# A change to a kernel

A Trainium2 kernel in raw Bass. Each change is traced through the code before it is run; then its result is given, and at the end why.

## The inputs

The reference program's inputs, by name, type and shape:

~~~text
x: float32 [1250, 768]
src: int32 [41250]
dst: int32 [41250]
L0_gnn_Wsrc: float32 [2, 768, 768]
L0_gnn_bsrc: float32 [2, 768]
L0_gnn_Wdst: float32 [2, 768, 768]
L0_gnn_bdst: float32 [2, 768]
L0_gnn_attn: float32 [2, 8, 96]
L0_gnn_ln_w: float32 [2, 768]
L0_gnn_ln_b: float32 [2, 768]
L0_gnn_on_w: float32 [768]
L0_gnn_on_b: float32 [768]
L0_mix_W_qkv: float32 [768, 2304]
L0_mix_b_qkv: float32 [2304]
L0_mix_W_out: float32 [768, 768]
L0_mix_b_out: float32 [768]
L0_ffn_in_weight: float32 [384, 768]
L0_ffn_in_bias: float32 [384]
L0_ffn_out_weight: float32 [384, 768]
~~~

## The kernel

This version passes the check below. Parts that the changes do not touch are left out, as marked.

~~~python
from contextlib import ExitStack, contextmanager
import concourse.bass as bass
from concourse import mybir
F32, BF16, I32 = mybir.dt.float32, mybir.dt.bfloat16, mybir.dt.int32
ALU, ACT, AX = mybir.AluOpType, mybir.ActivationFunctionType, mybir.AxisListType
P = 128
N, D, E = 1250, 768, 41250
LAYERS, H = 2, 8
HD = D // H
NT = -(-N // P)
FULL = N // P
LAST = N - FULL * P
KC = D // P
HALF = D // 2
HK = P // H
HW = HD + 1
QUAD = 4
HX = HD + QUAD
TX = H * HX
HM = 4
HH = H // HM
G = 4
ME = G * P
TILE_BITS = 7
UNROLL = 4
S = 32
QS = P // S
QS_BITS = 2
NS = NT * QS
TILES = (E + NS * (P - 1)) // P
NM = -(-TILES // G)
COLS = -(-NM * G // P)
SLOTS = COLS * P
NMX = SLOTS // G
SPLIT = 3
SP_ROWS = SPLIT * S
THIRD, THIRD_BITS = 171, 9
BANK = 512
# ... lines 39 to 46 left out
HC = HID // P
EP, ER = 125, E // 125
RAW = -(-E // ME) * ME
assert RAW <= E + ME and EP * ER == E and KC * HK == HD and 2 * MIX_D == P and 1 << TILE_BITS == P and all(p * THIRD >> THIRD_BITS == p // SPLIT for p in range(P)) and NMX * G == SLOTS
class Link:
    def __init__(self, engine, sem, at=0):
        self.engine, self.sem, self.at = engine, sem, at
    def __call__(self, instruction):
        self.at = self.at + 1
        instruction.then_inc(self.sem, 1)
        self.engine.wait_ge(self.sem, self.at)
def allocator(nc, ctx):
    def sb(name, shape, dtype=F32):
        return ctx.enter_context(nc.sbuf_tensor(name, shape, dtype))
# ... lines 61 to 64 left out
        sems = [ctx.enter_context(nc.semaphore(name)) for name in names]
# ... lines 66 to 72 left out
    sems = [ctx.enter_context(nc.semaphore(name)) for name in names]
# ... lines 74 to 82 left out
    def __init__(self, sb, name, sems, count=NT):
# ... lines 84 to 116 left out
        for _ in range(ROOT_STEPS):
# ... lines 118 to 135 left out
def sort_edges(src, dst, nc, iota_p, src_pad, dst_pad, unsorted, src_raw, dst_raw, **_):
    C = RAW // ME
    with nc.If(nc.values_load(unsorted[0:1, 0:1], min_val=0, max_val=E) > 0):
        with ExitStack() as ctx:
            sb = allocator(nc, ctx)
            fill = sb("so_fill", [1, RAW - E], I32)
            zeros = sb("so_zeros", [1, RAW - E], I32)
            node = sb("so_node", [P, NT])
            row_i, row, junk = sb("so_row_i", [P, ME], I32), sb("so_row", [P, ME]), sb("so_junk", [P, ME])
# ... lines 145 to 147 left out
            place = sb("so_place", [P, G], I32)
            ends = [sb(f"so_ends{k}", [P, G], I32) for k in range(2)]
            ps = ctx.enter_context(nc.psum_tensor("so_ps", [P, G], F32))
            made, raw_stored, row_loaded, row_free, order, ready, placed, place_ready, ends_loaded, place_seen = ctx.enter_context(signals(
# ... lines 152 to 155 left out
            with nc.Block() as block:
# ... lines 157 to 197 left out
                def _(pe):
                    with pe.Fori(0, C) as c:
                        pe.wait_ge(ready, c + 1)
                        pe.wait_ge(place_ready, c + 1)
                        for j in range(G):
                            for t in range(NT):
                                last = pe.matmul(ps[:, j:j + 1], same[:, t, j * P:(j + 1) * P], ones[:], start=t == 0, stop=t == NT - 1)
# ... lines 205 to 240 left out
        at = j * NM
# ... lines 242 to 246 left out
def persistent(nc, sb):
    def dram(name, shape, dtype=F32):
        return nc.dram_tensor(name, shape, dtype).ap()
    return dict(
        nc=nc,
        ident=sb("ident", [P, P]),
        iota_p=sb("iota_p", [P, 1]),
        node_of=sb("node_of", [P, 1]),
        split_of=sb("split_of", [P, 1]),
        iota_row=sb("iota_row", [P, P]),
        nodes=sb("nodes", [P, NT, D]),
        head_mask=sb("head_mask", [P, H]),
        head_rows=sb("head_rows", [P, P]),
        quarter_mask=sb("quarter_mask", [P, 2, G * HH]),
# ... lines 261 to 263 left out
        block_of=sb("block_of", [1, NM * G], I32),
# ... lines 265 to 279 left out
def by_head(ap):
    return ap.rearrange("p (g h r) -> p h g r", h=H, r=QUAD)
BANKS = 4
# ... lines 283 to 286 left out
JOINED, ALONE = ((0, 1), (2, 3)), (4, 5)
LOOPS = (NM - TAIL) // UNROLL
assert LOOPS * UNROLL + TAIL == NM
def landed(layer, b, rounds):
    return 16 * G * (layer * len(range(b, NM, UNROLL)) + rounds)
def places_of(nc, engine, places, m, macros, count=NS):
    return nc.values_load_multi_w_load_instructions(places[0:1, bass.ds(m * G, macros * G)], engines=(engine,), min_val=0, max_val=count - 1,
                                                    skip_runtime_bounds_check_because="a count of the blocks before the last one, or a spare one")[1]
def macro(i, k):
    return i * UNROLL + k, k % UNROLL, i + k // UNROLL
AT_SIGNALS = ("cleared", "index_ready", "index_seen", "place_ready", "turned_done", "bent", "heads_done", "scanned", "raised", "dropped",
              "turned_back", "weights_ready", "lined_ready", "spread_ready", "totalled", "added", "firsts", "merge_ready", "merged",
              "merge_seen", "joined")
def attend_signals(nc):
    return [nc.alloc_semaphore("at_" + s) for s in (*AT_SIGNALS, *(f"{s}{b}" for s in ("local_loaded", "flags_loaded", "gathered") for b in range(UNROLL)))]
class Ahead:
    def __init__(self, nc, sb):
        self.room = sb("ah_room", [P, 2 * G * TX])
        self.w_src, self.w_loaded = self.room[:, 0:KC * D].rearrange("p (c n) -> p c n", c=KC), nc.alloc_semaphore("ah_w_loaded")
        self.rows = [self.room[:, b * G * TX:(b + 1) * G * TX].rearrange("p (j x) -> p j x", j=G) for b in range(2)]
        self.place = [sb(f"ah_place{b}", [SP_ROWS, ME], BF16) for b in range(2)]
        self.index = [sb(f"ah_index{b}", [P, G], I32) for b in range(UNROLL)]
        self.attn_rows, self.attn_size, self.attn_sign = sb("ah_attn_rows", [KC, P]), sb("ah_attn_size", [P, KC]), sb("ah_attn_sign", [P, KC])
# ... lines 310 to 325 stand in the diff
        rise, drop, first_max = sb("at_rise", [P, 1]), sb("at_drop", [P, G * HH]), sb("at_first_max", [P, 1])
        weight = sb("at_weight", [P, G * H])
        factor = [sb(f"at_factor{b}", [P, G, HH]) for b in range(2)]
        lined = sb("at_lined", [P, G, S])
        spread = sb("at_spread", [P, G, H, S])
        reached, known, apart = sb("at_reached", [P, 1]), sb("at_known", [P, 1]), sb("at_apart", [P, 1])
        cont, single, cont_b, ends = sb("at_cont", [P, 1]), sb("at_single", [P, 1]), ahead.cont_b, ahead.ends
        gap, merge = sb("at_gap", [P, 2, G * HH]), sb("at_merge", [P, G, 2, HH])
        scaled = [[spread[:].rearrange("p j h d -> p (j h d)")[:, (j * HH + k) * HW:(j * HH + k + 1) * HW] for k in range(HH)] for j in range(G - 1)]
        turned = [psum(f"at_turned{c}") for c in range(BANKS)]
        heads = psum("at_heads")
        back = psum("at_back")
        total = [psum(f"at_total{b}") for b in range(2)]
        (cleared, index_ready, index_seen, place_ready, turned_done, bent, heads_done, scanned, raised, dropped, turned_back, weights_ready,
         lined_ready, spread_ready, totalled, added, firsts, merge_ready, merged, merge_seen, joined) = sems[0:len(AT_SIGNALS)]
        local_loaded, flags_loaded, gathered = (
            sems[len(AT_SIGNALS) + k * UNROLL:len(AT_SIGNALS) + (k + 1) * UNROLL] for k in range(3))
        def chunk(b, c):
            return (b * KC + c) % BANKS
# ... lines 345 to 348 left out
        with nc.Block() as block:
            @block.sync
            def _(sp):
                def load_local(m, b):
                    sp.dma_start(place[b][:], local_rows[bass.ds(m, 1)].rearrange("o j e -> o (j e)").broadcast_to([SP_ROWS, ME])).then_inc(local_loaded[b], 16)
                def load_flags(m, b):
                    sp.dma_start(flags[b][:].rearrange("p k e -> p (k e)"),
                                 run_flags[bass.ds(m, 1)].rearrange("o j f -> (o j) f").unsqueeze(1).broadcast_to([G, S, 2 * P])).then_inc(flags_loaded[b], 16)
# ... lines 357 to 394 left out
            def _(act):
# ... lines 396 to 414 left out
                def slot(turn, head, first=False, fresh=False):
                    if turn:
                        bend(turn[0], turn[1], 0, first)
                        bend(turn[0], turn[1], 1, first)
                    if head:
                        drops(head[0], head[1])
                        weights(head[0])
                    if turn:
                        bend(turn[0], turn[1], 2, first)
                        bend(turn[0], turn[1], 3, first)
                        bend(turn[0], turn[1], 4, first)
                    if head:
                        factors(head[0], head[1])
                    if turn:
                        bend(turn[0], turn[1], 5, first)
                act.sem_inc(bent, BANKS)
# ... lines 431 to 442 left out
            def _(pe):
                def turn_chunk(m, b, round, at, c):
                    if c == 0:
                        pe.wait_ge(gathered[b], landed(layer, b, round + 1))
                        pe.wait_ge(place_ready, m + 1)
                    pe.wait_ge(bent, m * KC + (c + 1))
                    for j in range(G):
                        into = turned[chunk(b, c)][:, j * P:(j + 1) * P]
                        pe.matmul(into, dst_rows[:, bass.ds(at[j], 1), c * P:(c + 1) * P].rearrange("p o d -> p (o d)"),
                                  place[b][:, j * P:(j + 1) * P], start=True, stop=False)
# ... lines 453 to 458 stand in the diff
                    for j in range(G):
                        pe.matmul(head_row(j), rows[b][:, j, D + 1::QUAD], ident[:], start=True, stop=False)
                    for c in ALONE:
                        pe.wait_ge(bent, m * KC + (BANKS + c + 1))
                        for j in range(G):
                            pe.matmul(head_row(j), sign_mask[:, c, :], relu[c][:, j * P:(j + 1) * P], start=False, stop=False)
                    for k, (_, c) in enumerate(JOINED):
                        pe.wait_ge(joined, m * len(JOINED) + (k + 1))
                        for j in range(G):
                            last = pe.matmul(head_row(j), sign_mask[:, c, :], relu[c][:, j * P:(j + 1) * P], start=False, stop=c == JOINED[-1][1])
                    last.then_inc(heads_done, 1)
                def turn_back(m):
                    pe.wait_ge(weights_ready, m * EXPS + EXPS)
                    pe.wait_ge(scanned, m * SCANS + (SCANS + 3))
                    pe.transpose(back[:, 0:P], shifted[:], ident[:]).then_inc(turned_back, 1)
                def sum_drops(m):
                    pe.wait_ge(dropped, m + 1)
                    pe.matmul(heads[:, P:P + G * HH], head_rows[:], drop[:], start=True, stop=True).then_inc(turned_back, 1)
                def messages(m, b, pair):
# ... lines 478 to 480 left out
                    for j in (2 * pair, 2 * pair + 1):
                        for h in range(H):
                            last = pe.matmul(part(j)[h % HM * S:(h % HM + 1) * S, h // HM, :], spread[:, j, h, :],
                                             rows[b][:, j, :].rearrange("p (g h r) -> p h g r", h=H, r=QUAD)[:, h], start=True, stop=True)
                    last.then_inc(totalled, 1)
                def slot(turn, head, message):
                    if turn:
                        at = places_of(nc, mybir.EngineType.PE, block_of, turn[0], 1)
                    if message:
                        for pair in range(2):
                            messages(message[0], message[1], pair)
                    if head:
                        sum_heads(head[0], head[1])
                    if turn:
                        for c in range(3):
                            turn_chunk(*turn, at, c)
                    if head:
                        turn_back(head[0])
                    if turn:
                        for c in range(3, 5):
                            turn_chunk(*turn, at, c)
                    if head:
                        sum_drops(head[0])
                    if turn:
# ... lines 505 to 511 stand in the diff
                        slot(macro(i, b + 2), macro(i, b + 1), macro(i, b))
                slot(macro(LOOPS, 2), macro(LOOPS, 1), macro(LOOPS, 0))
                slot(None, macro(LOOPS, 2), macro(LOOPS, 1))
                slot(None, None, macro(LOOPS, 2))
                pe.wait_ge(merge_ready, 1)
                pe.matmul(back[:, 0:2 * G * HH], head_rows[:], gap[:].rearrange("p s k -> p (s k)"), start=True, stop=True).then_inc(merged, 1)
            @block.vector
            def _(dve):
                def build_place(m, b, round):
                    dve.wait_ge(local_loaded[b], 16 * (round + 1))
                    dve.tensor_scalar(place[b][:], place[b][:], split_of[0:SP_ROWS], None, ALU.is_equal).then_inc(place_ready, 1)
# ... lines 523 to 527 left out
                def join(m):
                    for from_, c in JOINED:
                        dve.wait_ge(bent, m * KC + (BANKS + c + 1))
                        dve.scalar_tensor_tensor(relu[c][:], relu[from_][:], pair_sign[:, c:c + 1], relu[c][:], ALU.mult, ALU.add).then_inc(joined, 1)
# ... lines 532 to 540 left out
                def shift(m):
                    dve.wait_ge(scanned, m * SCANS + (SCANS + 2))
                    dve.tensor_tensor(shifted[:], heads[:, 0:P], right[:], ALU.subtract).then_inc(scanned, 1)
# ... lines 544 to 561 left out
                def slot(head, message, after=None, fresh=False, more=False):
                    if message:
                        at = places_of(nc, mybir.EngineType.DVE, sum_of, message[0], 1, NS + G - 1)
                    if head:
                        line_up(head[0], fresh)
                        join(head[0])
                    if message:
                        for j in range(G):
                            add_total(message[0], message[1], j, at)
                    if more:
                        copy_index(message[0] + UNROLL, message[1])
                    if head:
                        scan_left(*head)
                        scan_right(head[0], head[1])
                        shift(head[0])
                        first_maximum(head[0])
                    if after:
                        build_place(*after)
                    if head:
                        spread_out(head[0], head[1])
# ... lines 582 to 628 left out
PARTS = ((0, 3), (3, 3), (6, 4))
# ... lines 630 to 633 left out
def load_and_mix(keep, x, src, dst, W_qkv, b_qkv, nodes_t, kv, wq, q_bias, wq_loaded, q_bias_loaded, nc, nodes, ident, iota_p, node_of, iota_row,
                 row_valid, head_mask, head_rows, quarter_mask, src_pad, dst_pad, unsorted, **_):
    with ExitStack() as ctx:
        sb = allocator(nc, ctx)
# ... lines 638 to 642 left out
        zeros = sb("mx_zeros", [1, ME], I32)
        here_i, next_i = sb("mx_here_i", [EP, ER], I32), sb("mx_next_i", [EP, ER], I32)
        here, after, falls = sb("mx_here", [EP, ER]), sb("mx_after", [EP, ER]), sb("mx_falls", [EP, ER])
        count, ones = sb("mx_count", [EP, 1]), sb("mx_ones", [EP, P])
        shift = sb("mx_shift", [P, NT])
        turned = ctx.enter_context(nc.psum_tensor("mx_turned", [P, 2 * BANK], F32))
        key_ps = ctx.enter_context(nc.psum_tensor("mx_key_ps", [P, 2, BANK], F32))
        value_ps = ctx.enter_context(nc.psum_tensor("mx_value_ps", [P, 2, BANK], F32))
        kv_ps = ctx.enter_context(nc.psum_tensor("mx_kv_ps", [P, 2, BANK], F32))
# ... lines 652 to 661 left out
        with nc.Block() as block:
            @block.sync
            def _(sp):
                def load_x(g):
                    first, last = PARTS[g][0], min(sum(PARTS[g]), FULL)
# ... lines 667 to 739 left out
                def product(t, s, ps, taken, done):
                    if t == 0:
                        pe.wait_ge(w_loaded[s], 16)
                    else:
                        pe.wait_ge(taken, t)
                    for half in range(2):
                        for c in range(KC):
                            last = pe.matmul(ps[:, half, 0:HALF], nodes_t[:, c, t * P:(t + 1) * P], w[s][:, c, half * HALF:(half + 1) * HALF],
                                             start=c == 0, stop=c == KC - 1)
                    last.then_inc(done, 1)
# ... lines 750 to 852 left out
ROWS = 4
def mix_queries_out_and_index(keep, ahead, Wsrc, W_qkv, nodes_t, kv, wq, q_bias, wq_loaded, q_bias_loaded, out_loads, x, dst, w_out, out_bias, offset, out_loaded, mixed_t, x_mix, nc, ident, iota_p, node_of, split_of, iota_row, src_index,
                      dst_local, first_dst, still_first, block_of, sum_of, src_pad, dst_pad, local_rows, global_rows, run_flags, block_list, **_):
    with ExitStack() as ctx:
        sb = allocator(nc, ctx)
# ... lines 858 to 862 left out
        before = sb("ix_before", [1, 1])
# ... lines 864 to 874 left out
        rows_i, rows = (wq[b][:].rearrange("p c n -> p (c n)")[:, 0:COLS * 2 * P].rearrange("p (c k n) -> p c k n", c=COLS, k=2) for b in range(2))
# ... lines 876 to 880 left out
        row, same, near, diff = (sb("ix_" + s, [1, NM, G]) for s in ("row", "same", "near", "diff"))
        spare = sb("ix_spare", [1, G])
        runs = sb("ix_runs", [P, COLS, 2, P], BF16)
        banks = ctx.enter_context(nc.psum_tensor("mx_banks", [P, 8, BANK], F32))
        q_ps, num_ps, den_ps = ([banks[:, 2 * k + b, :] for b in range(2)] for k in range(3))
        out_ps, ps = [banks[:, 6:8, :], banks[:, 0:2, :]], banks[:, 2:5, :]
# ... lines 887 to 896 left out
        gathered = nc.alloc_semaphore("ix_gathered")
# ... lines 898 to 1184 left out
def mix(keep, ahead, sums, Wsrc, x, src, dst, W_qkv, b_qkv, W_out, b_out, on_b, k):
    nc = k["nc"]
    with ExitStack() as ctx:
        sb = allocator(nc, ctx)
# ... lines 1189 to 1195 left out
        w_out, out_bias, offset = sb("mx_wo", [P, KC, D]), sb("mx_bo", [P, D]), sb("mx_offset", [P, D])
# ... lines 1197 to 1202 left out
class RowNorms:
    def __init__(self, nc, sb, name, parts, kinds):
        self.exponent, self.order, self.rooted = sb(name + "_exponent", [P, kinds * max(n for _, n in parts)]), nc.alloc_semaphore(name + "_order"), nc.alloc_semaphore(name + "_rooted")
        self.parts, self.kinds, self.width = parts, kinds, max(n for _, n in parts)
# ... lines 1207 to 1212 left out
    def place(self, ap, t, kind):
# ... lines 1214 to 1227 left out
    def ready(self, engine, t, kind=0):
        engine.wait_ge(self.rooted, self.part_of(t) * self.kinds + kind + 1)
    def scales(self, step, part, kind=0):
# ... lines 1231 to 1236 left out
class Settle:
    def __init__(self, nc, sb, psum, name, layer, sums, nodes, ident, ln_w, ln_b, norms, spare_ps=None, spared=0):
        self.spare_ps, self.spared = spare_ps, spared
        self.norms, self.parts = norms, norms.parts
        self.layer, self.sums, self.nodes, self.ident, self.ln_w, self.ln_b = layer, sums, nodes, ident, ln_w, ln_b
        self.gain, self.offset = sb(name + "_gain", [P, D]), sb(name + "_offset", [P, D])
        self.mean = [sb(f"{name}_mean{b}", [P, D]) for b in range(2)]
        self.bent = [sb(f"{name}_bent{b}", [P, D]) for b in range(2)]
# ... lines 1245 to 1255 left out
    def move(self, pe, t):
        if t >= (2 if self.spare_ps is not None and t < self.spared else 1):
            pe.wait_ge(self.averaged, t - 1 if self.spare_ps is not None and t < self.spared else t)
        for k in range(HH):
            for m in range(HM):
                for q in range(QS):
                    last = pe.matmul(self.target(t)[q * S:(q + 1) * S, k, m * HW:(m + 1) * HW], self.ident[:, m * S:(m + 1) * S],
                                     self.sums[:, q * NT + t, k * HW:(k + 1) * HW], start=True, stop=True)
        last.then_inc(self.moved, 1)
    def heads(self, ap):
# ... lines 1266 to 1279 left out
    def bend(self, act, t):
# ... lines 1281 to 1283 left out
        act.activation(self.bent[t % 2][:], self.mean[t % 2][:], ACT.Relu, scale=-1.0).then_inc(self.below, 1)
        act.wait_ge(self.below, t + 1)
        act.activation(self.bent[t % 2][:], self.bent[t % 2][:], ACT.Exp, scale=-1.0).then_inc(self.exp_done, 1)
# ... lines 1287 to 1296 left out
    def square(self, act, t):
# ... lines 1298 to 1300 left out
        act.activation(self.junk[:], self.nodes[:, t, :], ACT.Square, bias=self.norms.centre_of(t), accum_out=self.norms.spread_of(t)).then_inc(self.squared, 1)
# ... lines 1302 to 1304 left out
    def close(self, dve, t, total=None):
        dve.wait_ge(self.shrunk, t + 1)
        self.norms.ready(dve, t)
        dve.scalar_tensor_tensor(self.nodes[:, t, :], self.nodes[:, t, :], self.norms.rstd_of(t), self.offset[:], ALU.mult, ALU.add,
                                 accum_out=total).then_inc(self.finished, 1)
TURN_PARTS = ((0, 1), (1, 2), (3, 2), (5, 2), (7, 2), (9, 1))
TURNS = len(TURN_PARTS)
MOVED_FIRST = sum(TURN_PARTS[1])
# ... lines 1313 to 1325 stand in the diff
            w_dst = room.rearrange("p (c n) -> p c n", c=KC)
            node_t = [sb(f"{name}_node_t{b}", [P, KC, P])[:] for b in range(2)]
        else:
            w_dst = sb(name + "_w_dst", [P, KC, D])[:]
# ... lines 1330 to 1336 stand in the diff
        (dst_w_loaded, attn_loaded, attn_ready, bias_loaded, turned_done, node_t_ready, product_done, product_taken, row_ready, order,
         split_ready, split_done, ones_made) = (nc.alloc_semaphore(f"{name}_{s}") for s in (
             "dst_w_loaded", "attn_loaded", "attn_ready", "bias_loaded", "turned_done", "node_t_ready", "product_done",
             "product_taken", "row_ready", "order", "split_ready", "split_done", "ones_made"))
        row_stored, parts_moved = ([nc.alloc_semaphore(f"{name}_{s}{b}") for b in range(2)] for s in ("row_stored", "parts_moved"))
        settle = Settle(nc, sb, moved_ps, f"se{layer}", layer - 1, sums, nodes, ident, ln_w, ln_b, RowNorms(nc, sb, name + "_norms", TURN_PARTS, 1), ps[1], 3) if layer else None
# ... lines 1343 to 1353 stand in the diff
                for signal in worn:
                    pool.sem_clear(signal)
                pool.sem_inc(fresh, 1)
# ... lines 1357 to 1364 left out
                for c in range(KC):
                    pool.dma_start(ahead.attn_rows[c:c + 1, :], attn.rearrange("l h d -> (l h d)")[layer * D:(layer + 1) * D]
                                 .rearrange("(h c g r) -> c g h r", c=KC, g=HK // QUAD, r=QUAD)[c:c + 1]).then_inc(attn_rows_loaded, 16)
                for j in range(G):
                    quarter, first, last = slice(j * S, (j + 1) * S), 1 + j * NM * P, (j + 1) * NM * P
                    pool.dma_start(ahead.cont_b[quarter], run_flags[0:1, j, 0:1].broadcast_to([S, 1])).then_inc(ends_loaded, 16)
                    for k, at in enumerate((first, last)):
                        pool.dma_start(ahead.ends[quarter, k:k + 1], global_rows[at:at + 1].rearrange("(o e) -> o e", o=1).broadcast_to([S, 1])).then_inc(ends_loaded, 16)
                if settle:
                    for turn in range(2, TURNS - 1):
                        scale(turn)
                    pool.wait_ge(settle.moved, NT)
                    scale(TURNS - 1)
                pool.memset(flat[:, held:], 0.0).then_inc(rest_cleared, 1)
                for b in range(2):
                    pool.wait_ge(row_stored[b], 16 * NT // 2)
                pool.wait_ge(product_done, 2 * NT)
                pool.wait_ge(index_ready, UNROLL)
                for b in range(2):
                    for j in range(G):
                        pool.sem_inc(rest_cleared, 1)
# ... lines 1386 to 1396 stand in the diff
                def load_w(into, w, loaded):
                    sp.dma_start(into, w[layer].rearrange("(c p) n -> p c n", p=P)).then_inc(loaded, 16)
                def store(t):
# ... lines 1400 to 1403 left out
                if settle:
                    load_w(w_src, Wsrc, ahead.w_loaded)
                sp.dma_start(prod[:], attn.rearrange("l h d -> l (h d)")[layer:layer + 1, :].broadcast_to([P, D])).then_inc(attn_loaded, 16)
                for s, b in enumerate((bsrc, bdst)):
                    sp.dma_start(bias[s][:], b[layer:layer + 1, :].broadcast_to([P, D])).then_inc(bias_loaded, 16)
                if settle:
                    for t in range(5):
                        store(t)
                    sp.wait_ge(settle.moved, NT)
                    load_w(w_dst, Wdst, dst_w_loaded)
                    for t in range(5, NT):
                        store(t)
                else:
                    load_w(w_dst, Wdst, dst_w_loaded)
                    for t in range(NT):
                        store(t)
                sp.wait_ge(fresh, 1)
# ... lines 1421 to 1433 stand in the diff
                    act.wait_ge(turned_done, i + 1)
# ... lines 1435 to 1447 stand in the diff
                if settle:
                    settle.bend(act, 0)
                    settle.square(act, 0)
# ... lines 1451 to 1461 left out
                            settle.square(act, t)
                        for t in third[0:1]:
                            settle.bend(act, t)
# ... lines 1465 to 1475 stand in the diff
            def _(pe):
                def turn_tile(i):
                    t = i % NT
                    if settle and i < NT:
                        pe.wait_ge(settle.finished, t + 1)
                    if i:
                        pe.wait_ge(node_t_ready, i)
# ... lines 1483 to 1500 stand in the diff
                    coming = turned_in(turn)
                    turn_tile(coming[0])
                    if turn == 0:
                        settle.move(pe, MOVED_FIRST)
                        pe.wait_ge(ahead.w_loaded, 16 * (layer + 1))
                    for n, t in enumerate(coming):
                        def between():
# ... lines 1508 to 1514 left out
                        product(t, w_src, between)
# ... lines 1516 to 1520 left out
                else:
                    pe.wait_ge(ahead.w_loaded, 16 * (layer + 1))
                    for t in range(NT):
                        product(t, w_src)
                pe.wait_ge(dst_w_loaded, 16)
                pe.wait_ge(attn_rows_loaded, 16 * KC)
                pe.transpose(moved_ps[:, 0, 0:KC], ahead.attn_rows[:], ident[0:KC, 0:KC]).then_inc(attn_turned, 1)
# ... lines 1528 to 1543 stand in the diff
                def source(t):
                    row = src_row[t % 2]
                    if t > 1:
                        dve.wait_ge(row_stored[t % 2], 16 * (t // 2))
                    add_bias(t, row, bias[0])
# ... lines 1549 to 1563 stand in the diff
                    step(dve.tensor_scalar(size[:], turned_attn, -1.0, None, ALU.mult))
                    step(dve.tensor_tensor(size[:], turned_attn, size[:], ALU.max))
                    step(dve.tensor_scalar(sign[:], turned_attn, 0.0, None, ALU.is_ge))
                    step(dve.tensor_scalar(sign[:], sign[:], 2.0, -1.0, ALU.mult, ALU.add))
                    for from_, c in JOINED:
                        step(dve.tensor_tensor(ahead.pair_sign[:, c:c + 1], sign[:, from_:from_ + 1], sign[:, c:c + 1], ALU.mult))
                    for c in range(KC):
                        step(dve.tensor_scalar(ahead.sign_mask[:, c, :], head_mask[:], sign[:, c:c + 1], 1.0 - SLOPE, ALU.mult, ALU.mult))
# ... lines 1572 to 1607 left out
                for b in range(UNROLL):
                    dve.tensor_copy(ahead.index[b][:], rows_of(src_index, b)).then_inc(index_ready, 1)
                destination(1)
                turn_attn()
                destination(2)
# ... lines 1613 to 1620 stand in the diff
    with ExitStack() as ctx:
        sb = allocator(nc, ctx)
        gain = sb("fi_gain", [P, D])
# ... lines 1624 to 1627 left out
        bias = sb("fi_bias", [P, HC])
# ... lines 1629 to 1632 left out
        turned = ctx.enter_context(nc.psum_tensor("fi_turned", [P, 2 * BANK], F32))
        hidden_ps = [ctx.enter_context(nc.psum_tensor(f"fi_hidden_ps{b}", [P, BANK], F32)) for b in range(2)]
        out_ps = ctx.enter_context(nc.psum_tensor("fi_out_ps", [P, 2, BANK], F32))
# ... lines 1636 to 1643 left out
        settle = Settle(nc, sb, moved_ps, "se", LAYERS - 1, sums, nodes, ident, ln_w, ln_b, norms, out_ps, AHEAD)
# ... lines 1645 to 1648 left out
        with nc.Block() as block:
# ... lines 1650 to 1745 left out
            def _(pe):
                def turn_node(t):
# ... lines 1748 to 1750 left out
                    for c in range(KC):
                        last = pe.transpose(turned[:, c * P:(c + 1) * P], nodes[:, t, c * P:(c + 1) * P], ident[:])
                    last.then_inc(turned_done, 1)
                def hide(t):
# ... lines 1755 to 1757 left out
                    for n in range(HC):
                        for c in range(KC):
                            last = pe.matmul(hidden_ps[t % 2][:, n * P:(n + 1) * P], w_in[:, c, n * P:(n + 1) * P], node_t[t % 2][:, c, :],
                                             start=c == 0, stop=c == KC - 1)
                    last.then_inc(hidden_done, 1)
                def put_out(t):
                    pe.wait_ge(hidden_ready, HC * (t + 1))
                    for half in range(2):
# ... lines 1766 to 1769 left out
                        for c in range(HC):
                            last = pe.matmul(out_ps[:, half, 0:HALF], hidden[t % 2][:, c, :], w_out[:, c, half * HALF:(half + 1) * HALF],
                                             start=c == 0, stop=c == HC - 1)
                        last.then_inc(out_done, 1)
                def turn_weights():
                    pe.wait_ge(w_in_loaded, 16)
                    for c in range(HC):
                        if c:
                            pe.wait_ge(w_ready, c)
                        for n in range(KC):
                            last = pe.transpose(turned[:, n * P:(n + 1) * P], w_in_rows[:, c, n * P:(n + 1) * P], ident[:])
# ... lines 1781 to 1805 left out
            def _(dve):
# ... lines 1807 to 1821 left out
                def add(t):
                    dve.wait_ge(node_ready, t + 1)
                    for half in range(2):
                        row = y[:, t, half * HALF:(half + 1) * HALF]
# ... lines 1826 to 1865 left out
def program(nc, x, src, dst, Wsrc, bsrc, Wdst, bdst, attn, ln_w, ln_b, on_w, on_b, W_qkv, b_qkv, W_out, b_out,
            in_weight, in_bias, out_weight, out):
    with ExitStack() as ctx:
        k = persistent(nc, allocator(nc, ctx))
        sums = allocator(nc, ctx)("sums", [P, NS + G - 1, HH * HW])
        sems = attend_signals(nc)
        with ExitStack() as inner, ExitStack() as held:
            ahead, worn = Ahead(nc, allocator(nc, inner)), []
# ... lines 1874 to 1885 stand in the diff
        + ['L0_mix_' + n for n in ('W_qkv', 'b_qkv', 'W_out', 'b_out')]
        + ['L0_ffn_' + n for n in ('in_weight', 'in_bias', 'out_weight')])
def kernel(**inputs):
# ... lines 1889 to 1902 left out
~~~

## The check

Each version is built for the chip and then run in the instruction-level simulator with its race detector on. The run must end, and the outputs must be finite and agree with the reference within bounds. A version can fail by a data race, a semaphore race, a deadlock, NaN or inf, wrong values, a read of memory that it has not written, or a refusal by the build. The simulator fills memory that was never written with NaN and refuses most reads of bytes that still belong to an earlier tile. The race detector takes semaphore waits and drains, with what follows from them, as order. Queue order serves between TensorE's matmuls and transposes, except in the row-tile case below; on another engine it does not order a compute instruction's write after an earlier compute instruction's read, whatever the distance. It also counts as data races, when nothing orders them, two engines on one PSUM bank and 32-partition quadrant, reads included; two matmuls from different row tiles of one tiling mode into one bank and quadrant; and two Pool instructions in which different Q7 cores both read or both write the same 16 partitions, the cores being counted from each operand's start partition. A wait on an engine's compute instruction covers its earlier compute instructions. Most reads of SBUF or PSUM bytes last written under another tensor's name are refused, padding included.

## Change 1, to the kernel above

~~~diff
--- before.py
+++ after.py
@@ -310,16 +310,16 @@
         self.cont_b, self.ends = sb("ah_cont_b", [P, 1], BF16), sb("ah_ends", [P, 2])
         self.pair_sign, self.sign_mask = sb("ah_pair_sign", [P, KC]), sb("ah_sign_mask", [P, KC, H])
 def attend(layer, ahead, sums, table, local_rows, run_flags, src_index, dst_local, first_dst, still_first, block_of, sum_of,
-           iota_row, split_of, ident, head_rows, quarter_mask, dst_rows, sems, nc, **_):
+           parts_moved, iota_row, split_of, ident, head_rows, quarter_mask, dst_rows, sems, nc, **_):
     with ExitStack() as ctx:
         def sb(name, shape, dtype=F32):
             return ctx.enter_context(nc.sbuf_tensor(f"{name}_{layer}", shape, dtype))
         def psum(name):
             return ctx.enter_context(nc.psum_tensor(f"{name}_{layer}", [P, BANK], F32))
+        relu = [sb(f"at_relu{c}", [P, ME]) for c in range(KC)]
         rows = [*ahead.rows, *(sb(f"at_rows{b}", [P, G, TX])[:] for b in range(2, UNROLL))]
         index, attn_size, pair_sign, sign_mask = ahead.index, ahead.attn_size, ahead.pair_sign, ahead.sign_mask
         place = [*ahead.place, *(sb(f"at_place{b}", [SP_ROWS, ME], BF16) for b in range(2, UNROLL))]
-        relu = [sb(f"at_relu{c}", [P, ME]) for c in range(KC)]
         flags = [sb(f"at_flags{b}", [P, 2, P], BF16) for b in range(UNROLL)]
         left = [sb(f"at_left{b}", [P, P]) for b in range(2)]
         right, shifted = sb("at_right", [P, P]), sb("at_shifted", [P, P])
@@ -453,6 +453,24 @@
                         last = pe.matmul(into, rows[b][:, j, c * P:(c + 1) * P], ident[:],
                                          is_transpose=True, start=False, stop=True)
                     last.then_inc(turned_done, 1)
+                def first_turn(m, b):
+                    at = places_of(nc, mybir.EngineType.PE, block_of, m, 1)
+                    pe.wait_ge(gathered[b], landed(layer, b, 1))
+                    pe.wait_ge(bent, BANKS)
+                    for c in range(BANKS):
+                        for j in range(G):
+                            pe.matmul(turned[chunk(b, c)][:, j * P:(j + 1) * P], rows[b][:, j, c * P:(c + 1) * P], ident[:],
+                                      is_transpose=True, start=True, stop=False)
+                    pe.wait_ge(place_ready, m + 1)
+                    for moved in parts_moved:
+                        pe.wait_ge(moved, MOVES * NT // 2)
+                    for c in range(BANKS):
+                        for j in range(G):
+                            last = pe.matmul(turned[chunk(b, c)][:, j * P:(j + 1) * P], dst_rows[:, bass.ds(at[j], 1), c * P:(c + 1) * P].rearrange("p o d -> p (o d)"),
+                                             place[b][:, j * P:(j + 1) * P], start=False, stop=True)
+                        last.then_inc(turned_done, 1)
+                    for c in range(BANKS, KC):
+                        turn_chunk(m, b, 0, at, c)
                 def sum_heads(m, b):
                     pe.wait_ge(scanned, m * SCANS + SCANS)
                     pe.wait_ge(weights_ready, m * EXPS + EXPS)
@@ -505,7 +523,7 @@
                         turn_chunk(*turn, at, 5)
                 pe.sem_inc(weights_ready, EXPS)
                 pe.sem_inc(added, ADDS)
-                slot(macro(0, 0), None, None)
+                first_turn(0, 0)
                 slot(macro(0, 1), macro(0, 0), None)
                 with pe.Fori(0, LOOPS) as i:
                     for b in range(UNROLL):
@@ -1313,13 +1331,22 @@
 assert sum(n for _, n in TURN_PARTS) == NT
 def turned_in(turn):
     return range(TURN_PARTS[turn][0], sum(TURN_PARTS[turn])) if 0 <= turn < TURNS else ()
-def heads_half(ap, half):
-    return ap.rearrange("p (g x) -> p g x", x=H * QUAD)[:, :, half * H * QUAD // 2:(half + 1) * H * QUAD // 2]
+def heads_piece(ap, piece, pieces):
+    return ap.rearrange("p (g x) -> p g x", x=H * QUAD)[:, :, piece * H * QUAD // pieces:(piece + 1) * H * QUAD // pieces]
+END_PIECES = 4
+MOVES = QS * 16
+def pieces_of(t):
+    return END_PIECES if t + 1 == NT else 2
+def split_no(t, s, piece):
+    return 2 * SPLIT * t + 1 + (SPLIT * piece + s if t + 1 == NT else 2 * s + piece)
+def splits_to(t):
+    return 2 * SPLIT * t + SPLIT * pieces_of(t)
 def turnover(layer, ahead, Wsrc, bsrc, Wdst, bdst, attn, ln_w, ln_b, sums, dst_rows, worn, index_ready, place_ready, local_loaded, gathered, nc, ident, split_of, local_rows, nodes, table, head_mask,
              src_index, run_flags, global_rows, **_):
     with ExitStack() as ctx:
         sb = allocator(nc, ctx)
         name = f"pr{layer}"
+        parts = [sb(f"{name}_parts{b}", [P, SPLIT, D], BF16) for b in range(2)]
         room = sums[:].rearrange("p s d -> p (s d)")[:, 0:KC * D]
         w_src, bias = ahead.w_src, [sb(f"{name}_b{s}", [P, D]) for s in range(2)]
         if layer:
@@ -1330,7 +1357,6 @@
             node_t = [turned_nodes(sums)[:, :, t * P:(t + 1) * P] for t in range(NT)]
         attn_lin, prod = sb(name + "_attn_lin", [P, D]), sb(name + "_prod", [P, D])
         src_row = [ahead.room[:, KC * D + b * TX:KC * D + (b + 1) * TX] for b in range(2)]
-        parts = [sb(f"{name}_parts{b}", [P, SPLIT, D], BF16) for b in range(2)]
         turned = ctx.enter_context(nc.psum_tensor(name + "_turned", [P, 2 * BANK], F32))
         ps = [ctx.enter_context(nc.psum_tensor(f"{name}_ps{b}", [P, 2, BANK], F32)) for b in range(2)]
         moved_ps = ctx.enter_context(nc.psum_tensor(name + "_moved_ps", [P, 2, BANK], F32))
@@ -1343,11 +1369,14 @@
         dst_row = settle.junk if layer else sb(name + "_dst_row", [P, D])
         attn_rows_loaded, attn_turned, ends_loaded, fresh, rest_cleared, sums_cleared = (nc.alloc_semaphore(f"{name}_{s}") for s in (
             "attn_rows_loaded", "attn_turned", "ends_loaded", "fresh", "rest_cleared", "sums_cleared"))
-        MOVES = QS * 16
         held = KC * D if layer else NT * D
         flat = sums[:].rearrange("p s d -> p (s d)")
         def buffer(i):
             return node_t[i % len(node_t)]
+        def piece_of(bank, piece, pieces):
+            width = D // pieces
+            at = piece * width % HALF
+            return bank[:, piece * width // HALF, at:at + width]
         with nc.Block() as block:
             @block.gpsimd
             def _(pool):
@@ -1386,11 +1415,12 @@
                         pool.indirect_dma_start(ahead.rows[b][:, j, :], None, table,
                                                 bass.IndirectOffsetOnAxis(ahead.index[b][:, j:j + 1], 0)).then_inc(gathered[b], 16)
                 if settle:
-                    pool.wait_ge(product_done, 4 * NT)
-                    pool.memset(flat[:, 0:held], 0.0).then_inc(sums_cleared, 1)
+                    for piece in range(END_PIECES):
+                        pool.wait_ge(product_done, 4 * NT - 2 + piece + 1)
+                        pool.memset(w_dst[:, :, piece * D // END_PIECES:(piece + 1) * D // END_PIECES], 0.0).then_inc(sums_cleared, 1)
                 else:
                     for t in range(NT):
-                        pool.wait_ge(product_done, 2 * (NT + t + 1))
+                        pool.wait_ge(product_done, 2 * (NT + t) + pieces_of(t))
                         pool.memset(node_t[t], 0.0).then_inc(sums_cleared, 1)
             @block.sync
             def _(sp):
@@ -1421,13 +1451,12 @@
                 for b in range(2):
                     sp.dma_start(ahead.place[b][:], local_rows[b:b + 1].rearrange("o j e -> o (j e)").broadcast_to([SP_ROWS, ME])).then_inc(local_loaded[b], 16)
                 for t in range(NT):
-                    sp.wait_ge(split_done, 2 * (SPLIT * t + SPLIT))
+                    sp.wait_ge(split_done, splits_to(t))
                     for q in range(QS if t + 1 < NT else QS // 2):
                         sp.dma_start(dst_rows[:, t + q * NT, :], parts[t % 2][q * S:(q + 1) * S, :, :]).then_inc(parts_moved[t % 2], 16)
                 sp.wait_ge(ends_loaded, 16 * 3 * G)
                 for b in range(2):
                     sp.wait_ge(row_stored[b], 16 * NT // 2)
-                    sp.wait_ge(parts_moved[b], MOVES * NT // 2)
             @block.scalar
             def _(act):
                 def copy_turned(i):
@@ -1435,13 +1464,21 @@
                     if i >= len(node_t):
                         act.wait_ge(product_done, 2 * (i - len(node_t) + 1))
                     act.activation(buffer(i), turned[:, 0:D].rearrange("p (c n) -> p c n", c=KC), ACT.Copy).then_inc(node_t_ready, 1)
+                def split_piece(t, s, piece):
+                    act.wait_ge(split_ready, split_no(t, s, piece))
+                    act.activation(heads_piece(parts[t % 2][:, s, :], piece, pieces_of(t)), heads_piece(dst_row[:], piece, pieces_of(t)),
+                                   ACT.Copy).then_inc(split_done, 1)
                 def split(t):
                     if t > 1:
                         act.wait_ge(parts_moved[t % 2], MOVES * (t // 2))
                     for s in range(SPLIT):
                         for half in range(2):
-                            act.wait_ge(split_ready, 2 * (SPLIT * t + s) + half + 1)
-                            act.activation(heads_half(parts[t % 2][:, s, :], half), heads_half(dst_row[:], half), ACT.Copy).then_inc(split_done, 1)
+                            split_piece(t, s, half)
+                def split_last(t):
+                    act.wait_ge(parts_moved[t % 2], MOVES * (t // 2))
+                    for piece in range(END_PIECES):
+                        for s in range(SPLIT):
+                            split_piece(t, s, piece)
                 def scale_attn():
                     act.wait_ge(attn_loaded, 16)
                     act.activation(by_head(attn_lin[:]), prod[:].rearrange("p (h g r) -> p h g r", h=H, r=QUAD), ACT.Copy, scale=SLOPE).then_inc(attn_ready, 1)
@@ -1465,11 +1502,12 @@
                     copy_turned(NT)
                 else:
                     scale_attn()
-                for t in range(NT):
-                    if settle and t + 1 < NT:
+                for t in range(NT - 1):
+                    if settle:
                         copy_turned(NT + t + 1)
                     split(t)
-                act.wait_ge(split_done, 2 * SPLIT * NT)
+                split_last(NT - 1)
+                act.wait_ge(split_done, splits_to(NT - 1))
                 for q in range(QS // 2, QS):
                     act.dma_start(dst_rows[:, NT - 1 + q * NT, :], parts[(NT - 1) % 2][q * S:(q + 1) * S, :, :]).then_inc(parts_moved[(NT - 1) % 2], 16)
             @block.tensor
@@ -1483,18 +1521,19 @@
                     for c in range(KC):
                         last = pe.transpose(turned[:, c * P:(c + 1) * P], nodes[:, t, c * P:(c + 1) * P], ident[:])
                     last.then_inc(turned_done, 1)
-                def product(i, w, between=None):
+                def product(i, w, between=None, pieces=2):
                     if settle:
                         pe.wait_ge(node_t_ready, i + 1)
                     if i > 1:
                         pe.wait_ge(product_taken, i - 1)
                     if settle and i == 1:
                         pe.wait_ge(settle.averaged, settle.spared)
-                    for half in range(2):
-                        if half and between:
+                    for piece in range(pieces):
+                        if piece and between:
                             between()
+                        columns = slice(piece * D // pieces, (piece + 1) * D // pieces)
                         for c in range(KC):
-                            last = pe.matmul(ps[i % 2][:, half, 0:HALF], buffer(i)[:, c, :], w[:, c, half * HALF:(half + 1) * HALF],
+                            last = pe.matmul(piece_of(ps[i % 2], piece, pieces), buffer(i)[:, c, :], w[:, c, columns],
                                              start=c == 0, stop=c == KC - 1)
                         last.then_inc(product_done, 1)
                 def first_pass(turn):
@@ -1528,16 +1567,18 @@
                 for t in range(NT):
                     if settle and t + 1 < NT:
                         turn_tile(NT + t + 1)
-                    product(NT + t, w_dst)
+                    product(NT + t, w_dst, pieces=pieces_of(t))
             @block.vector
             def _(dve):
                 step, settling = Link(dve, order), Link(dve, settle.order) if settle else None
+                def add_piece(i, row, offset, piece, pieces):
+                    heads, columns = slice(piece * H // pieces, (piece + 1) * H // pieces), slice(piece * D // pieces, (piece + 1) * D // pieces)
+                    dve.wait_ge(product_done, 2 * i + piece + 1)
+                    step(dve.tensor_tensor(by_head(row[:, 0:D])[:, heads], piece_of(ps[i % 2], piece, pieces).rearrange("p (h g r) -> p h g r", h=H // pieces, r=QUAD),
+                                           offset[:, columns].rearrange("p (h g r) -> p h g r", h=H // pieces, r=QUAD), ALU.add))
                 def add_bias(i, row, offset, ready=()):
                     for half in range(2):
-                        heads = slice(half * H // 2, (half + 1) * H // 2)
-                        dve.wait_ge(product_done, 2 * i + half + 1)
-                        step(dve.tensor_tensor(by_head(row[:, 0:D])[:, heads], ps[i % 2][:, half, 0:HALF].rearrange("p (h g r) -> p h g r", h=H // 2, r=QUAD),
-                                               offset[:, half * HALF:(half + 1) * HALF].rearrange("p (h g r) -> p h g r", h=H // 2, r=QUAD), ALU.add))
+                        add_piece(i, row, offset, half, 2)
                         for signal in ready:
                             dve.sem_inc(signal, 1)
                     dve.sem_inc(product_taken, 1)
@@ -1549,15 +1590,24 @@
                     step(dve.tensor_tensor(prod[:], row[:, 0:D], attn_lin[:], ALU.mult))
                     step(dve.tensor_reduce(row[:, D + 1::QUAD], by_head(prod[:]), AX.XY, ALU.add))
                     dve.sem_inc(row_ready, 1)
+                def take_rest(t, s, piece):
+                    dve.wait_ge(split_done, split_no(t, s, piece))
+                    rest = heads_piece(dst_row[:], piece, pieces_of(t))
+                    step(dve.tensor_tensor(rest, rest, heads_piece(parts[t % 2][:, s, :], piece, pieces_of(t)), ALU.subtract))
+                    dve.sem_inc(split_ready, 1)
                 def destination(t):
                     add_bias(NT + t, dst_row, bias[1], (split_ready,))
                     for s in range(SPLIT - 1):
                         for half in range(2):
-                            dve.wait_ge(split_done, 2 * (SPLIT * t + s) + half + 1)
-                            rest = heads_half(dst_row[:], half)
-                            step(dve.tensor_tensor(rest, rest, heads_half(parts[t % 2][:, s, :], half), ALU.subtract))
-                            dve.sem_inc(split_ready, 1)
-                    dve.wait_ge(split_done, 2 * (SPLIT * t + SPLIT))
+                            take_rest(t, s, half)
+                    dve.wait_ge(split_done, splits_to(t))
+                def last_destination(t):
+                    for piece in range(END_PIECES):
+                        add_piece(NT + t, dst_row, bias[1], piece, END_PIECES)
+                        dve.sem_inc(split_ready, 1)
+                        for s in range(SPLIT - 1):
+                            take_rest(t, s, piece)
+                    dve.wait_ge(split_done, splits_to(t))
                 def turn_attn():
                     size, sign, turned_attn = ahead.attn_size, ahead.attn_sign, moved_ps[:, 0, 0:KC]
                     dve.wait_ge(attn_turned, 1)
@@ -1613,8 +1663,10 @@
                 for b in range(2):
                     dve.wait_ge(local_loaded[b], 16)
                     dve.tensor_scalar(ahead.place[b][:], ahead.place[b][:], split_of[0:SP_ROWS], None, ALU.is_equal).then_inc(place_ready, 1)
-                for t in range(3, NT):
+                for t in range(3, NT - 1):
                     destination(t)
+                last_destination(NT - 1)
+    return parts_moved
 LAST_PARTS = tuple((t, 2) for t in range(0, NT, 2))
 AHEAD = 6
 def finish(on_w, in_weight, in_bias, out_weight, out, ln_w, ln_b, sums, nc, ident, nodes, x_mix, **_):
@@ -1874,12 +1926,12 @@
             mix(lambda names: kept_signals(nc, held, worn, names), ahead, sums, Wsrc, x, src, dst, W_qkv, b_qkv, W_out, b_out, on_b, k)
             dst_rows = inner.enter_context(nc.sbuf_tensor("dst_rows", [SP_ROWS, NS, D], BF16, side="right"))
             for layer in range(LAYERS):
-                turnover(layer, ahead, Wsrc, bsrc, Wdst, bdst, attn, ln_w, ln_b, sums, dst_rows, worn=sems[0:-UNROLL] if layer else worn,
+                parts_moved = turnover(layer, ahead, Wsrc, bsrc, Wdst, bdst, attn, ln_w, ln_b, sums, dst_rows, worn=sems[0:-UNROLL] if layer else worn,
                          index_ready=sems[AT_SIGNALS.index("index_ready")], place_ready=sems[AT_SIGNALS.index("place_ready")],
                          local_loaded=sems[len(AT_SIGNALS):len(AT_SIGNALS) + 2], gathered=sems[-UNROLL:], **k)
                 if layer == 0:
                     held.close()
-                attend(layer, ahead, sums, dst_rows=dst_rows, sems=sems, **k)
+                attend(layer, ahead, sums, dst_rows=dst_rows, parts_moved=parts_moved, sems=sems, **k)
         finish(on_w, in_weight, in_bias, out_weight, out, ln_w, ln_b, sums, **k)
 _INS = (['x', 'src', 'dst']
         + ['L0_gnn_' + n for n in ('Wsrc', 'bsrc', 'Wdst', 'bdst', 'attn', 'ln_w', 'ln_b', 'on_w', 'on_b')]
~~~

### Trace

**Step 1. The hunks, in order.**
- `attend` takes `parts_moved`. `relu` becomes its first SBUF allocation.
- `first_turn` is new on TensorE. It touches `turned` (4 banks), `dst_rows`, `place[0]`, `rows[0]`, and waits on `gathered`, `bent`, `place_ready`, `parts_moved`.
- `slot(macro(0, 0), None, None)` becomes `first_turn(0, 0)`.
- `heads_half` becomes `heads_piece`. `END_PIECES`, `MOVES`, `pieces_of`, `split_no`, `splits_to` are added.
- In `turnover`, `parts` becomes the first allocation, and `piece_of` cuts the two banks of `ps[b]` into pieces.
- With `settle`, Pool's final clears now wait per piece on `product_done`.
- SP waits `splits_to(t)` and drops its `parts_moved` waits at the end of the block.
- ScalarE gains `split_piece` and `split_last`.
- TensorE's `product` gains `pieces`. The last tile uses 4.
- VectorE gains `add_piece`, `take_rest`, `last_destination`.
- `turnover` returns `parts_moved`, and the caller passes it on.

**Step 2. Split counts.** NT = 10 and SPLIT = 3. For t = 0, `split_no` gives 1 + 2s + piece, so 1..6, and `splits_to(0)` is 6. For t = 8 it gives 49..54. For t = 9 the base is 55, plus 3·piece + s, so 55..66, and `splits_to(9)` = 54 + 12 = 66. ScalarE's `split_last` loops piece, then s, and makes the increments in that order. VectorE increments `split_ready` once after each add and twice in `take_rest` for each piece: three per piece, twelve in all. `take_rest(9, 0, 0)` waits for `split_done` 55, which ScalarE reaches after `split_ready` 55. The chain advances, with no circular wait.

**Step 3. Product counts and the pool clears.** Each product up to i = 18 adds 2, making 38. The last one, i = 19, adds 4, reaching 42. With layer > 0, the pool waits for `4 * NT - 2 + piece + 1` = 39, 40, 41, 42. Each clear covers 192 columns of `w_dst`, which only that piece of the last product still reads. The four clears make up `held` = KC·D elements. In layer 0, `2 * (NT + t) + pieces_of(t)` is 22 for t = 0 and 42 for t = 9. These clears are ordered after the reads. `last_destination` leaves out the `product_taken` increment; no product i = 21 exists to wait for it.

**Step 4. Where do the four pieces lie in PSUM?** `ps[b]` is `[P, 2, BANK]` of F32: each index of the middle dimension is one 2 KiB bank. `piece_of` has width = 192 and HALF = 384:
- piece 0: bank 0, columns 0:192
- piece 1: bank 0, columns 192:384
- piece 2: bank 1, columns 0:192
- piece 3: bank 1, columns 192:384

With two pieces, width = 384 and the halves fall in separate banks. With four, neighbours share a bank.

**Step 5. Does anything keep VectorE off that bank while TensorE writes the next piece?** For t = 9, `product(19, w_dst, pieces=4)` waits at its head on `node_t_ready` (with settle) and `product_taken` 18. Then it runs `for piece in range(pieces)`; `between` is None, so no wait stands between pieces. Piece 0 ends with `last.then_inc(product_done, 1)`, value 39, and TensorE goes straight on to six matmuls into bank 0, columns 192:384, all 128 partitions.

VectorE runs `dve.wait_ge(product_done, 2 * i + piece + 1)` with i = 19, piece = 0, hence 39, then reads `piece_of(ps[i % 2], 0, 4)`: bank 0, columns 0:192, all partitions. The wait covers piece 0 only. TensorE waits for nothing from VectorE before piece 1. The piece 0 read and the piece 1 writes are therefore unordered, on two engines, in one bank and all four quadrants.

The Trainium skill's PSUM page says that a TensorE write and a VectorE read of one bank × quadrant at once collide even on disjoint columns, and that the guard must be by bank × quadrant, not by address. The check counts such a pair as a data race.

Could VectorE's own chain order it? `step` makes VectorE wait on its own `order`, and the `split_done` waits come after the read. None of them reaches TensorE. The same holds for piece 2 against piece 3 in bank 1. Every layer does this, beginning with layer 0.

**Step 6. The moved DMA wait.** `parts_moved[b]` reaches 5 tiles × 4 DMAs × 16 = 320, and `MOVES * NT // 2` = 64·5 = 320. `first_turn` waits on both before it reads `dst_rows`. `relu` (12288 bytes) is the first allocation of `attend`, where `parts` (9216 bytes) was the first of `turnover`. If both stacks begin at one address, DMAs still reading `parts` meet only `relu`, which is written after `turned_done`, hence after those waits. The allocator's body is left out.

**Step 7. Do the written bits survive `first_turn`?** For each c, four transposes go into `turned[chunk(b, c)][:, j * P:(j + 1) * P]` with `start=True, stop=False`. The four column ranges fill one bank over all partitions. The skill's PSUM page says that a first matmul clears the bits of the whole bank on the quadrants written, and that two groups open in one bank × quadrant cannot both use it. The transpose for j = 1 clears the bits j = 0 set; after j = 3 only columns 384:512 hold set bits.

The second loop, with `start=False`, then overwrites columns 0:384 with the `dst_rows` product alone and adds only for j = 3. The old order, still in `turn_chunk`, closes group j before j + 1 opens. On a chip, blocks 0, 1 and 2 of macro 0 thus lose their source part in chunks 0 to 3: finite, wrong attention inputs.

**Step 8. Waits of `first_turn`.** `act.sem_inc(bent, BANKS)` supplies `bent` 4. `turn_chunk` for c = 4 waits on `bent` 5, from bend 0, which follows the first `turned_done`. `turned_done` gets four plus two increments, as six chunks gave before. No deadlock shows.

**Step 9. Weighing.** Two faults stand. The bank conflict between VectorE's read of an even piece and TensorE's write of the odd one is unordered on every schedule, and falls in the layer 0 `turnover`. The lost partial sums come only afterwards, in `attend`. The race should be reported first. Wrong values would follow on a chip.

Verdict before the run: it fails with a data race (chance of passing: 2 in 100).

### Result

The version failed with a data race.

~~~text
PsumBankConflict: PSUM bank conflict (core 0): DVE READ(pr0_ps1) and the earlier PE WRITE(pr0_ps1) both use PSUM bank 4, partitions 0-31, and nothing orders them: the earlier instruction is PE instruction #878 and engine DVE is only synchronized with PE instructions through #872.
Prior Instruction I-3339 :  PE Matmult out=[dt.float32@pr0_ps1_set+192:[[1024, 128], [1, 192]]] in=[dt.float32@pr0_w_dst_set+4032:[[4608, 128], [1, 192]], dt.float32@sums_set+7552:[[8342, 128], [1, 128]]] start_tensor_calc=False stop_tensor_calc=True tile_size=(128, 128) tile_position=(0, 0)  update:S[pr0_product_done]++1
Current Instruction I-3756 : DVE TensorTensor wait:S[pr0_product_done]>=39 out=[dt.float32@pr0_dst_row_set:[[768, 128], [4, 2], [32, 24], [1, 4]]] in=[dt.float32@pr0_ps1_set:[[1024, 128], [1, 192]], dt.float32@pr0_b1_set:[[768, 128], [1, 192]]] op=AluOpType.add  update:S[pr0_order]++1
~~~

## Trying a fix

Step 5 found this: product_done 39 admits the DVE read of pr0_ps1 columns 0:192, while piece 1 writes +192 in bank 4. Each piece needs its own bank; turned is idle by then. Step 7's slip, repeated bit clearing in first_turn, is mended too.

~~~diff
--- before.py
+++ after.py
@@ -461,5 +461,5 @@
                         for j in range(G):
                             pe.matmul(turned[chunk(b, c)][:, j * P:(j + 1) * P], rows[b][:, j, c * P:(c + 1) * P], ident[:],
-                                      is_transpose=True, start=True, stop=False)
+                                      is_transpose=True, start=j == 0, stop=False)
                     pe.wait_ge(place_ready, m + 1)
                     for moved in parts_moved:
@@ -1376,6 +1376,8 @@
         def piece_of(bank, piece, pieces):
             width = D // pieces
-            at = piece * width % HALF
-            return bank[:, piece * width // HALF, at:at + width]
+            if piece < 2:
+                return bank[:, piece, 0:width]
+            at = (piece - 2) * BANK
+            return turned[:, at:at + width]
         with nc.Block() as block:
             @block.gpsimd
~~~

Pieces 0 and 1 take the two banks of ps[1], pieces 2 and 3 those of turned, whose last copy is covered by node_t_ready 20 where settle exists; layer 0 needs no turned tiles. In first_turn one clear per bank lets later fp32 transposes overwrite, and the products then add everywhere. PSUM size is unchanged. The remaining risk is the moved DMA wait, since allocator and block-end lines are left out, and any hidden waiter on sums_cleared. Chance of passing: 79 in 100.

The patched version stopped with an error in the simulator.

~~~text
RuntimeError: I-4635: start=False matmul into at_turned0_0 outside an open accumulation group in that PSUM bank (none started, already stopped, or the data belongs to another group): missing start=True?
~~~

### A second try, on top of the first

The bank conflict no longer stops the run, so pieces in separate banks were right; the patch of first_turn fell short. I-4635 is a start=False matmul into at_turned0_0 outside an open group. After j=0 opened columns 0:128, the transposes for j=1 to 3 wrote other columns without start=True; then the product for j=0 set stop=True before those for j=1 to 3. The message does not say which write it names, and perhaps both break the rule. Starting all four at once is no cure, because step 7 shows each start clearing the bank's bits. A bank can therefore hold one open group. The repair opens only j=0 of each bank before the waits, by a plain product with ident as in sum_heads, closes it with its dst_rows product, and runs j=1 to 3 as turn_chunk does.

~~~diff
--- before.py
+++ after.py
@@ -459,7 +459,5 @@
                     pe.wait_ge(bent, BANKS)
                     for c in range(BANKS):
-                        for j in range(G):
-                            pe.matmul(turned[chunk(b, c)][:, j * P:(j + 1) * P], rows[b][:, j, c * P:(c + 1) * P], ident[:],
-                                      is_transpose=True, start=j == 0, stop=False)
+                        pe.matmul(turned[chunk(b, c)][:, 0:P], rows[b][:, 0, c * P:(c + 1) * P], ident[:], start=True, stop=False)
                     pe.wait_ge(place_ready, m + 1)
                     for moved in parts_moved:
@@ -467,6 +465,10 @@
                     for c in range(BANKS):
                         for j in range(G):
-                            last = pe.matmul(turned[chunk(b, c)][:, j * P:(j + 1) * P], dst_rows[:, bass.ds(at[j], 1), c * P:(c + 1) * P].rearrange("p o d -> p (o d)"),
-                                             place[b][:, j * P:(j + 1) * P], start=False, stop=True)
+                            into = turned[chunk(b, c)][:, j * P:(j + 1) * P]
+                            last = pe.matmul(into, dst_rows[:, bass.ds(at[j], 1), c * P:(c + 1) * P].rearrange("p o d -> p (o d)"),
+                                             place[b][:, j * P:(j + 1) * P], start=j > 0, stop=j == 0)
+                            if j:
+                                last = pe.matmul(into, rows[b][:, j, c * P:(c + 1) * P], ident[:],
+                                                 is_transpose=True, start=False, stop=True)
                         last.then_inc(turned_done, 1)
                     for c in range(BANKS, KC):
~~~

Each bank now holds one open group at a time, and every group closes before the next start clears the bits. The last instruction per bank still raises turned_done, so its count stays at four plus two. Multiplying fp32 rows by ident adds only zeros to each value, so the bounds should hold. The j=0 work still precedes the parts_moved waits. What remains is the reuse of the bytes of parts by relu, which rests on left-out allocator lines. Chance of passing: 84 in 100.

The patched version passed the check.

The patched version passes in the simulator; it was not run on a chip. The patch cures both faults. It gives up part of the early work: the transposes for j = 1 to 3 now follow the `parts_moved` waits. "Each piece needs its own bank" is too strong: in `product`, waits on VectorE's reads before pieces 1 and 3 would also serve. "A bank can therefore hold one open group" is too strict for the chip: several groups on disjoint columns may be open if only the first matmul issued in that bank and quadrant has a start. The first patch of `first_turn` had that form, and what refused it was the simulator's rule on groups, the product for j = 0 having set `stop=True` before those for j = 1 to 3. The message names one instruction, so it does not show that "both break the rule". No run tested the plain opening product against a transpose, nor the moved waits, alone.

## Why change 1 failed

The deciding rule is stated by the check, and by the Trainium skill's PSUM page: guard by bank and quadrant, not by columns. Before the change each half of a product had a bank of its own, so the missing wait inside `product` did no harm.

`first_turn` needs a second rule. A start clears the written bits of the whole bank on the quadrants written, so no matmul with a start may come there while another group is still to add to its sums. Closing each group before the next start, as `turn_chunk` does, is one way to keep to this. For the matmuls of this kernel, the simulator also refuses a `start=False` matmul outside an open group.

A chip would be harmed by the first fault: that page says this overlap raises `PSUM_COLLISION` and mostly spoils the read.

The trace in hindsight. The forecast before the first run was right. Step 5 decided it, and the name `pr0_ps1` confirms the first layer. The counts in steps 2, 3 and 6 hold on recounting: `split_done` 55 to 66, `product_done` 42, `parts_moved` 320.

Step 6 rests on where `nc.sbuf_tensor` places each tensor, which is not printed. Its closing remark is loose: the `sb` inside `allocator` is printed and only wraps that call. Step 8 relies on the unprinted body of `bend`.

Step 7's fault was never run as the change wrote it, because the race stopped that version. The wrong values it predicts were not seen. The first patch, with one start per bank, was refused for a `start=False` matmul outside an open group. The patched version keeps one group open per bank.

To carry over. When a matmul output is cut into smaller pieces so that another engine can read each one early, map every piece to its PSUM bank and quadrant. If neighbouring pieces share one, a per-piece completion wait does not keep the next piece's writes off the read. When matmuls are regrouped, check as well that no start falls in a bank and quadrant where another group is still open.
